# A change to a kernel

A Trainium2 kernel in Tile. Each change is traced through the code before it is run; then its result is given, and at the end why.

## The inputs

From the reference program:

~~~python
kernel_name = 'mk_xattn_ffn_d2_seqx_r8_1f17cd'
~~~

The reference program's inputs, by name, type and shape:

~~~text
x: float32 [8, 128, 512]
ctx_4096: float32 [8, 128, 512]
mask_1x1xSxS2_ff0: float32 [1, 1, 128, 128]
L0_xattn_Wq: float32 [512, 512]
L0_xattn_bq: float32 [512]
L0_xattn_Wk: float32 [512, 512]
L0_xattn_bk: float32 [512]
L0_ffn_W: float32 [512, 512]
L0_ffn_b: float32 [512]
L0_ffn_A: float32 [64, 512]
L0_ffn_B: float32 [512, 64]
L0_ffn_gate_w: float32 [4, 512]
L0_ffn_gate_b: float32 [4]
L1_xattn_q_proj_w: float32 [4096, 512]
L1_xattn_k_proj_w: float32 [1024, 512]
L1_xattn_v_proj_w: float32 [1024, 512]
L1_xattn_o_proj_w: float32 [512, 4096]
L1_xattn_q_norm_w: float32 [128]
L1_xattn_k_norm_w: float32 [128]
L1_ffn_gate_w: int32 [512, 1792]
L1_ffn_gate_z: int32 [4, 1792]
L1_ffn_gate_s: float32 [4, 1792]
L1_ffn_up_w: int32 [512, 1792]
L1_ffn_up_z: int32 [4, 1792]
L1_ffn_up_s: float32 [4, 1792]
L1_ffn_down_w: int32 [1792, 512]
L1_ffn_down_z: int32 [14, 512]
L1_ffn_down_s: float32 [14, 512]
~~~

## The kernel

This version passes the check below.

~~~python
import math
from contextlib import ExitStack, nullcontext
import concourse.bass as bass
import concourse.tile as tile
from concourse import mybir
from concourse.masks import make_identity
from concourse._compat import with_exitstack
F32 = mybir.dt.float32
F32R = mybir.dt.float32r
I32 = mybir.dt.int32
AF = mybir.ActivationFunctionType
ALU = mybir.AluOpType
AX = mybir.AxisListType
PSUM = bass.MemoryType.PSUM
P = 128
D = 512
KT = D // P
NB = 8
HB = 4
TOK = HB * P
NG = 8
NREP = 4
HD = 128
SQ = 32
NQ = P // SQ
IC = 1792
NI = IC // P
LN_EPS = 1e-5
RMS_EPS = 1e-5
def f32(ap):
    return ap.bitcast(F32)
@with_exitstack
def tile_layers(ctx: ExitStack, tc: tile.TileContext, t, out: bass.AP):
    nc = tc.nc
    def pool(stack, name, bufs, space=None):
        kw = {"space": space} if space is not None else {}
        return stack.enter_context(tc.tile_pool(name=name, bufs=bufs, reuse_waits="tile", **kw))
    const = pool(ctx, "const", 1)
    stage = pool(ctx, "stage", 3)
    small = pool(ctx, "small", 3)
    big = pool(ctx, "big", 2)
    dram = ctx.enter_context(tc.tile_pool(name="dram", bufs=1, space=bass.MemoryType.DRAM))
    ident = const.tile([P, P], F32, name="ident")
    make_identity(nc, ident)
    nhalf = const.tile([P, 16], F32, name="nhalf")
    nc.vector.memset(nhalf, -0.5)
    def split_pool(h, lo, src):
        nc.gpsimd.tensor_scalar(h, src, 1.0, 1.0, ALU.mult, ALU.mult)
        nc.gpsimd.tensor_tensor(lo, src, f32(h), ALU.subtract)
    def split_fast(h, lo, src):
        nc.scalar.copy(h, src)
        nc.vector.tensor_tensor(lo, src, f32(h), ALU.subtract)
    def load_split(dram_ap, h, lo, split, n=D):
        s = stage.tile([P, D], F32, name="wstage")
        nc.sync.dma_start(s[:, :n], dram_ap)
        split(h, lo, s[:, :n])
    def mm3(o, ah, al, bh, bl, start, stop):
        nc.tensor.matmul(o, ah, bl, start=start, stop=False)
        nc.tensor.matmul(o, ah, bh, start=False, stop=False)
        nc.tensor.matmul(o, al, bh, start=False, stop=stop)
    def layernorm_x(x):
        st = small.tile([P, 6], F32, name="bnst")
        nc.vector.bn_stats(st, x)
        mv = small.tile([P, 2], F32, name="mv")
        nc.vector.bn_aggr(mv, st)
        rstd = small.tile([P, 1], F32, name="rstd")
        nc.gpsimd.tensor_scalar(rstd, mv[:, 1:2], 1.0, LN_EPS, ALU.mult, ALU.add)
        nc.gpsimd.tensor_tensor(rstd, rstd, nhalf[:, 0:1], ALU.pow)
        xn = stage.tile([P, D], F32, name="xn", bufs=2)
        nc.vector.tensor_scalar(xn, x, mv[:, 0:1], rstd, ALU.subtract, ALU.mult)
        return xn
    def layernorm_t(xn, nh, nl, cols, ps_tr, extra=None, tag="tr"):
        tp = ps_tr.tile([P, KT, P], F32, name=tag)
        for k in range(KT):
            nc.tensor.transpose(tp[:, k, :], xn[:, k * P : (k + 1) * P], ident)
        nc.scalar.copy(nh[:, :, cols], tp)
        nc.vector.tensor_tensor(nl[:, :, cols], tp, f32(nh[:, :, cols]), ALU.subtract)
        if extra is not None:
            nc.scalar.copy(extra[:, :, cols], tp)
    def layernorm_T(hf, ps_tr, extra=None):
        nh = big.tile([P, KT, TOK], F32R, name="xnT_h")
        nl = big.tile([P, KT, TOK], F32R, name="xnT_l")
        for b in range(HB):
            layernorm_t(layernorm_x(xs[hf][:, b, :]), nh, nl, slice(b * P, (b + 1) * P), ps_tr, extra)
        return nh, nl
    xs = [const.tile([P, HB, D], F32, name=f"xs{hf}") for hf in range(2)]
    s0 = ctx.enter_context(ExitStack())
    cpool = pool(s0, "cpool", 1)
    kvp = pool(s0, "kvp", 2)
    w0 = pool(s0, "w0", 1)
    l0 = pool(s0, "l0", 1)
    cTh = [cpool.tile([P, KT, TOK], F32R, name=f"cT_h{hf}") for hf in range(2)]
    cTl = [cpool.tile([P, KT, TOK], F32R, name=f"cT_l{hf}") for hf in range(2)]
    def load_ctxT(hf, split):
        for k in range(KT):
            load_split(
                t["ctxT"][k * P : (k + 1) * P, hf * TOK : (hf + 1) * TOK],
                cTh[hf][:, k, :], cTl[hf][:, k, :], split,
            )
    ps_tr = pool(s0, "ps_tr", 2, PSUM)
    ps_s = pool(s0, "ps_s", 1, PSUM)
    ps_kv = pool(s0, "ps_kv", 3, PSUM)
    ps_mm = pool(s0, "ps_mm", 2, PSUM)
    wts = {}
    def tile_w0(nm):
        wts[nm] = tuple(
            w0.tile([P, KT, D], F32R, name=("wq0_" if nm == "WqT" else "wkf0_") + p) for p in "hl"
        )
    tile_w0("WqT")
    tile_w0("WkT")
    def load_w0(nm, split):
        h, lo = wts[nm]
        for k in range(KT):
            load_split(t[nm][k * P : (k + 1) * P, :], h[:, k, :], lo[:, k, :], split)
    bq_sb = w0.tile([P, KT], F32, name="bq_sb")
    bk_sb = w0.tile([P, KT], F32, name="bk_sb")
    b0 = w0.tile([P, D], F32, name="b0")
    gb = w0.tile([P, 4], F32, name="gb")
    ag = w0.tile([P, KT, P], F32, name="ag")
    bTh, bTl = (w0.tile([P, D], F32R, name=f"bT_{p}") for p in "hl")
    nc.vector.memset(ag[:, :, 68:128], 0.0)
    scale0 = 1.0 / math.sqrt(D)
    def proj_T(w, src, bias, dst):
        for j in range(KT):
            ps = ps_mm.tile([P, TOK], F32, name="mm")
            cols = slice(j * P, (j + 1) * P)
            for k in range(KT):
                mm3(
                    ps, w[0][:, k, cols], w[1][:, k, cols], src[0][:, k, :], src[1][:, k, :],
                    k == 0, k == KT - 1,
                )
            nc.scalar.activation(dst[:, j, :], ps, AF.Identity, bias=bias[:, j : j + 1])
    def layer0(hf):
        xt = xs[hf]
        xn = layernorm_T(hf, ps_tr)
        kT = l0.tile([P, KT, TOK], F32, name="k0T", bufs=2)
        proj_T(wts["WkT"], (cTh[hf], cTl[hf]), bk_sb, kT)
        yield
        qT = l0.tile([P, KT, TOK], F32, name="qx", bufs=2)
        proj_T(wts["WqT"], xn, bq_sb, qT)
        yield
        sp = ps_s.tile([P, HB, P], F32, name="s")
        for b in range(HB):
            cols = slice(b * P, (b + 1) * P)
            for j in range(KT):
                nc.tensor.matmul(
                    sp[:, b, :], qT[:, j, cols], kT[:, j, cols], start=(j == 0), stop=(j == KT - 1)
                )
        nm = small.tile([P, HB], F32, name="nm")
        nc.vector.tensor_reduce(nm, sp, AX.X, ALU.max, negate=True)
        nms = l0.tile([P, HB], F32, name="nms")
        nc.vector.tensor_scalar(nms, nm, scale0, None, ALU.mult)
        pr = l0.tile([P, HB, P], F32, name="p0")
        sm = small.tile([P, HB], F32, name="sm")
        for b in range(HB):
            nc.scalar.activation(
                pr[:, b, :], sp[:, b, :], AF.Exp, bias=nms[:, b : b + 1], scale=scale0,
                accum_out=sm[:, b : b + 1],
            )
        rs = small.tile([P, HB], F32, name="rs")
        nc.vector.reciprocal(rs, sm)
        yield
        tp = ps_tr.tile([P, HB, P], F32, name="tr")
        for b in range(HB):
            nc.tensor.transpose(tp[:, b, :], pr[:, b, :], ident)
        pTh = l0.tile([P, HB, P], F32R, name="p0T")
        pTl = l0.tile([P, HB, P], F32, name="p0").bitcast(F32R)
        nc.scalar.copy(pTh, tp)
        nc.vector.tensor_tensor(pTl, tp, f32(pTh), ALU.subtract)
        for b in range(HB):
            ch, cl = (l0.tile([P, D], F32R, name=f"cn_{p}", bufs=1) for p in "hl")
            load_split(t["ctx"][hf * HB + b], ch, cl, split_pool)
            ps = ps_mm.tile([P, D], F32, name="mm")
            mm3(ps, pTh[:, b, :], pTl[:, b, :], ch, cl, True, True)
            nc.vector.scalar_tensor_tensor(
                xt[:, b, :], ps, rs[:, b : b + 1], xt[:, b, :], ALU.mult, ALU.add
            )
        yield
        xf = l0.tile([P, KT, TOK], F32, name="qx", bufs=2)
        nh, nl = layernorm_T(hf, ps_tr, xf)
        for b in range(HB):
            nc.gpsimd.tensor_tensor(xt[:, b, :], xt[:, b, :], b0, ALU.add)
        yield
        agp = ps_s.tile([P, HB, P], F32, name="s")
        for b in range(HB):
            cols = slice(b * P, (b + 1) * P)
            for k in range(KT):
                nc.tensor.matmul(
                    agp[:, b, :], xf[:, k, cols], ag[:, k, :], start=(k == 0), stop=(k == KT - 1)
                )
        gs = l0.tile([P, HB, 4], F32, name="gs")
        nc.vector.tensor_tensor(
            gs, agp[:, :, 64:68], gb.unsqueeze(1).to_broadcast([P, HB, 4]), ALU.add
        )
        gm = l0.tile([P, HB], F32, name="gm")
        nc.vector.tensor_reduce(gm, gs, AX.X, ALU.max)
        ge = l0.tile([P, HB, 4], F32, name="ge")
        nc.vector.tensor_tensor(ge, gs, gm.unsqueeze(2).to_broadcast([P, HB, 4]), ALU.subtract)
        nc.scalar.activation(ge, ge, AF.Exp)
        gsum = l0.tile([P, HB], F32, name="gsum")
        nc.vector.tensor_reduce(gsum, ge, AX.X, ALU.add)
        nc.vector.reciprocal(gsum, gsum)
        nc.vector.tensor_tensor(ge, ge, gsum.unsqueeze(2).to_broadcast([P, HB, 4]), ALU.mult)
        top = l0.tile([P, HB], F32, name="top")
        nc.vector.tensor_reduce(top, ge, AX.X, ALU.max)
        rtop = l0.tile([P, HB], F32, name="rtop")
        nc.vector.reciprocal(rtop, top)
        fac = l0.tile([P, HB, 4], F32, name="fac")
        nc.vector.tensor_tensor(fac[:, :, 0], top, rtop, ALU.mult)
        hi = l0.tile([P, HB, 4], F32, name="ghi")
        lo_ = l0.tile([P, HB, 4], F32, name="glo")
        nc.vector.tensor_copy(hi[:, :, 3], gs[:, :, 3])
        nc.vector.tensor_tensor(hi[:, :, 2], gs[:, :, 2], gs[:, :, 3], ALU.max)
        nc.vector.tensor_tensor(hi[:, :, 1], gs[:, :, 1], hi[:, :, 2], ALU.max)
        nc.vector.tensor_copy(lo_[:, :, 1], gs[:, :, 0])
        nc.vector.tensor_tensor(lo_[:, :, 2], gs[:, :, 1], lo_[:, :, 1], ALU.max)
        nc.vector.tensor_tensor(lo_[:, :, 3], gs[:, :, 2], lo_[:, :, 2], ALU.max)
        nc.vector.tensor_tensor(fac[:, :, 1:4], hi[:, :, 1:4], lo_[:, :, 1:4], ALU.is_gt)
        nc.vector.tensor_tensor(
            fac[:, :, 1:4], fac[:, :, 1:4], fac[:, :, 0:1].to_broadcast([P, HB, 3]), ALU.mult
        )
        hm = l0.tile([P, HB, P], F32, name="p0")
        for j, (a, z) in enumerate(((0, 8), (8, 16), (16, 32), (32, 64))):
            nc.vector.tensor_tensor(
                hm[:, :, 64 + a : 64 + z], agp[:, :, a:z], fac[:, :, j : j + 1].to_broadcast([P, HB, z - a]),
                ALU.mult,
            )
        nc.scalar.copy(hm[:, :, 0:64].bitcast(F32R), hm[:, :, 64:128])
        nc.vector.tensor_tensor(
            hm[:, :, 64:128].bitcast(F32R), hm[:, :, 64:128], hm[:, :, 0:64], ALU.subtract
        )
        yield
        tp = ps_tr.tile([P, HB, P], F32, name="tr")
        for b in range(HB):
            nc.tensor.transpose(tp[:, b, :], hm[:, b, :], ident)
        hmT = l0.tile([P, HB, P], F32R, name="p0T")
        nc.scalar.copy(hmT, tp)
        wh, wl = wts["WT"]
        for b in range(HB):
            cols = slice(b * P, (b + 1) * P)
            ps = ps_mm.tile([P, D], F32, name="mm")
            for k in range(KT):
                mm3(ps, nh[:, k, cols], nl[:, k, cols], wh[:, k, :], wl[:, k, :], k == 0, False)
            nc.tensor.matmul(ps, hmT[:, b, :], bTl, start=False, stop=False)
            nc.tensor.matmul(ps, hmT[:, b, :], bTh, start=False, stop=True)
            nc.vector.tensor_tensor(xt[:, b, :], ps, xt[:, b, :], ALU.add)
    wk_st, cT_st = (l0.tile([P, KT, TOK], F32, name="qx", bufs=2) for _ in range(2))
    wq_st = l0.tile([P, KT, TOK], F32, name="k0T", bufs=2)
    for k in range(KT):
        rows = slice(k * P, (k + 1) * P)
        nc.sync.dma_start(cT_st[:, k, :], t["ctxT"][rows, 0:TOK])
        nc.sync.dma_start(wk_st[:, k, :], t["WkT"][rows, :])
    for b in range(HB):
        nc.sync.dma_start(xs[0][:, b, :], t["x"][b])
    nc.sync.dma_start(bk_sb, t["bk"])
    nc.sync.dma_start(bq_sb, t["bq"])
    for k in range(KT):
        nc.sync.dma_start(wq_st[:, k, :], t["WqT"][k * P : (k + 1) * P, :])
    h, lo = wts["WkT"]
    for k in range(KT):
        split_fast(cTh[0][:, k, :], cTl[0][:, k, :], cT_st[:, k, :])
        split_fast(h[:, k, :], lo[:, k, :], wk_st[:, k, :])
    h, lo = wts["WqT"]
    for k in range(KT):
        (split_pool if k > 1 else split_fast)(h[:, k, :], lo[:, k, :], wq_st[:, k, :])
    A, B = layer0(0), layer0(1)
    next(A)
    load_ctxT(1, split_pool)
    for b in range(HB):
        nc.sync.dma_start(xs[1][:, b, :], t["x"][HB + b])
    nc.sync.dma_start(b0, t["ffn_b"].to_broadcast([P, D]))
    nc.sync.dma_start(gb, t["gate_b"].to_broadcast([P, 4]))
    nc.sync.dma_start(ag[:, :, 0:64], t["AT"].rearrange("(k p) r -> p k r", p=P))
    nc.sync.dma_start(ag[:, :, 64:68], t["gwT"].rearrange("(k p) r -> p k r", p=P))
    bs = stage.tile([P, D], F32, name="wstage")
    nc.sync.dma_start(bs[0:64, :], t["BT"])
    nc.sync.dma_start(bs[64:128, :], t["BT"])
    split_pool(bTh, bTl, bs)
    next(B)
    next(A)
    tile_w0("WT")
    load_w0("WT", split_pool)
    next(B)
    done = False
    order = [A, B]
    while order:
        for it in list(order):
            try:
                next(it)
            except StopIteration:
                order.remove(it)
    def rms_factor(ssq, n, kind):
        ms = small.tile([P, 4], F32, name="ms" + kind)
        nc.gpsimd.tensor_scalar(ms[:, :n], ssq, 1.0 / HD, RMS_EPS, ALU.mult, ALU.add)
        r = small.tile([P, 4], F32, name="rr" + kind)
        nc.gpsimd.tensor_tensor(r[:, :n], ms[:, :n], nhalf[:, :n], ALU.pow)
        return r
    wqn = const.tile([P, HD], F32, name="wqn")
    wkn = const.tile([P, HD], F32, name="wkn")
    nc.sync.dma_start(wqn, t["qnw"].to_broadcast([P, HD]))
    nc.sync.dma_start(wkn, t["knw"].to_broadcast([P, HD]))
    nc.vector.scalar_tensor_tensor(wkn, wkn, 1.0 / math.sqrt(HD), wqn, ALU.mult, ALU.mult)
    kT_d, v_d = {}, {}
    for g in range(NG):
        for hf in range(2):
            kT_d[g, hf] = dram.tile([P, NQ, HB * SQ], F32, name=f"kT_d{g}_{hf}")
            v_d[g, hf] = dram.tile([2, P, HB * HD], F32, name=f"v_d{g}_{hf}")
    def kv_group(g):
        wst = kvp.tile([P, KT, 2 * HD], F32, name="wkv", bufs=1)
        nc.sync.dma_start(wst, t["kvT"][g].rearrange("(k p) n -> p k n", p=P))
        wh, wl = (kvp.tile([P, KT, 2 * HD], F32R, name=f"wkv_{p}") for p in "hl")
        for k in range(KT):
            split_fast(wh[:, k, :], wl[:, k, :], wst[:, k, :])
        for hf in range(2):
            kn = kvp.tile([P, HB, HD], F32, name="kn", bufs=1)
            vh = kvp.tile([P, HB, HD], F32R, name="vh")
            vl = kvp.tile([P, HB, HD], F32R, name="vl")
            for b0_ in (0, 2):
                ps = ps_kv.tile([P, 2, 2 * HD], F32, name="kv")
                for i in range(2):
                    cols = slice((b0_ + i) * P, (b0_ + i + 1) * P)
                    for k in range(KT):
                        mm3(
                            ps[:, i, :], cTh[hf][:, k, cols], cTl[hf][:, k, cols], wh[:, k, :], wl[:, k, :],
                            k == 0, k == KT - 1,
                        )
                ssq = small.tile([P, 2], F32, name="kssq")
                for i in range(2):
                    junk = small.tile([P, HD], F32, name="junk", bufs=2)
                    nc.scalar.activation(junk, ps[:, i, 0:HD], AF.Square, accum_out=ssq[:, i : i + 1])
                bs = slice(b0_, b0_ + 2)
                nc.scalar.copy(vh[:, bs, :], ps[:, :, HD:])
                nc.vector.tensor_tensor(vl[:, bs, :], ps[:, :, HD:], f32(vh[:, bs, :]), ALU.subtract)
                rk = rms_factor(ssq, 2, "k")
                for i in range(2):
                    nc.vector.scalar_tensor_tensor(
                        kn[:, b0_ + i, :], ps[:, i, 0:HD], rk[:, i : i + 1], wkn, ALU.mult, ALU.mult
                    )
            nc.sync.dma_start(v_d[g, hf][0], f32(vh).rearrange("p b d -> p (b d)"))
            nc.sync.dma_start(v_d[g, hf][1], f32(vl).rearrange("p b d -> p (b d)"))
            kb = kvp.tile([P, NQ, HB, SQ], F32, name="kT", bufs=1)
            nc.vector.transpose(
                kb.rearrange("p j b a -> p b j a"), kn.rearrange("p b (j c) -> p b j c", c=SQ)
            )
            nc.sync.dma_start(kT_d[g, hf], kb.rearrange("p j b a -> p j (b a)"))
    for g in range(NG):
        kv_group(g)
    s0.close()
    mask_sb = const.tile([P, P], F32, name="mask_sb")
    sg_sb = const.tile([P, NI, KT], F32, name="sg_sb")
    su_sb = const.tile([P, NI, KT], F32, name="su_sb")
    sd_sb = const.tile([P, KT, NI], F32, name="sd_sb")
    nc.sync.dma_start(mask_sb, t["mask"])
    nc.sync.dma_start(sg_sb, t["gsT"].rearrange("(c p) g -> p c g", p=P))
    nc.sync.dma_start(su_sb, t["usT"].rearrange("(c p) g -> p c g", p=P))
    nc.sync.dma_start(sd_sb, t["dsT"].rearrange("(c p) g -> p c g", p=P))
    NE = 3
    LAG = 3
    fth = pool(ctx, "fth", NE)
    l1s = ctx.enter_context(ExitStack())
    pwo = pool(l1s, "pwo", 6)
    pv = pool(l1s, "pv", 3)
    pat = pool(l1s, "pat", 2)
    pk = pool(l1s, "pk", 3)
    wk = pool(l1s, "wk", 2)
    pst = pool(l1s, "pst", 5)
    pwq = pool(l1s, "pwq", 7)
    pp = l1s.enter_context(ExitStack())
    ps_tr = pool(pp, "ps_tr1", 2, PSUM)
    ps_s = pool(pp, "ps_s1", 2, PSUM)
    ps_o = pool(pp, "ps_o", 2, PSUM)
    ps_q = pool(pp, "ps_q", 2, PSUM)
    blocks = [(g, hf) for g in range(NG - 2) for hf in range(2)]
    blocks += [(NG - 2, 0), (NG - 1, 0), (NG - 1, 1), (NG - 2, 1)]
    wsets, wset = [], []
    for j, (g, hf) in enumerate(blocks):
        if j == 0 or blocks[j - 1][0] != g:
            wsets.append((g, HB * j))
        wset.append(len(wsets) - 1)
    NU = NG * NB
    INT0 = 12
    FILL = {61:3,62:4,63:7,64:4,65:12}
    wq, wo, kTt, vht, vlt = ({} for _ in range(5))
    qs, rqs, qTs, prs, pTs, aTs = ({} for _ in range(6))
    staged = {}
    def load_dma(kind, v, k):
        g = wsets[v][0]
        w = staged[kind, v, k] = pst.tile([P, D], F32, name="wst")
        if kind == "q":
            src = t["qpT"][k * P : (k + 1) * P, g * D : (g + 1) * D]
        else:
            src = t["opT"][(g * NREP + k) * HD : (g * NREP + k + 1) * HD, :]
        nc.sync.dma_start(w, src)
    def load_cut(kind, v, k):
        h, lo = ((pwq if kind == "q" else pwo).tile([P, D], F32R, name=f"w{kind}_{p}") for p in "hl")
        (split_pool if v else split_fast)(h, lo, staged.pop((kind, v, k)))
        (wq if kind == "q" else wo)[v, k] = (h, lo)
    def kv_load(g, hf):
        queue = nc.scalar if (g, hf) == blocks[0] else nc.sync
        kTt[g, hf] = pk.tile([P, NQ, HB, SQ], F32, name="kT")
        for k in range(NQ):
            queue.dma_start(
                kTt[g, hf][k * SQ : (k + 1) * SQ].rearrange("p i b a -> p i (b a)"),
                kT_d[g, hf][:, k, :].rearrange("(i c) e -> c i e", c=SQ),
            )
        for i, (d, p) in enumerate(((vht, "h"), (vlt, "l"))):
            d[g, hf] = pv.tile([P, HB, HD], F32R, name=f"v{p}")
            queue.dma_start(f32(d[g, hf]).rearrange("p b d -> p (b d)"), v_d[g, hf][i])
    def q_stage(u):
        j, i = divmod(u, HB)
        v, cols = wset[j], slice(i * P, (i + 1) * P)
        nh, nl = xn1[blocks[j][1]]
        ps = ps_q.tile([P, D], F32, name="mm")
        for k in range(KT):
            mm3(ps, nh[:, k, cols], nl[:, k, cols], *wq[v, k], k == 0, k == KT - 1)
        q = wk.tile([P, D], F32, name="q")
        nc.scalar.copy(q, ps)
        ssq = small.tile([P, NREP], F32, name="qssq")
        for r in range(NREP):
            junk = wk.tile([P, HD], F32, name="junkq", bufs=2)
            nc.scalar.activation(
                junk, ps[:, r * HD : (r + 1) * HD], AF.Square, accum_out=ssq[:, r : r + 1]
            )
        qs[u] = q
        rqs[u] = rms_factor(ssq, NREP, "q")
    def qT_stage(u):
        tp = ps_tr.tile([P, NREP, P], F32, name="tr")
        for r in range(NREP):
            nc.tensor.transpose(tp[:, r, :], qs[u][:, r * HD : (r + 1) * HD], ident)
        qTs[u] = wk.tile([P, NREP, P], F32, name="qT", bufs=9)
        nc.scalar.copy(qTs[u], tp)
    last_s = [None]
    def s_stage(u):
        j, i = divmod(u, HB)
        sp = ps_s.tile([P, NREP, P], F32, name="s")
        for r in range(NREP):
            last_s[0] = nc.tensor.matmul(
                sp[:, r, :], qTs[u][:, r, :], kTt[blocks[j]][:, :, i, :], start=True, stop=True
            )
        for r in range(NREP):
            nc.vector.scalar_tensor_tensor(
                sp[:, r, :], sp[:, r, :], rqs[u][:, r : r + 1], mask_sb, ALU.mult, ALU.add
            )
        nm = small.tile([P, NREP], F32, name="nm")
        nc.vector.tensor_reduce(nm, sp, AX.X, ALU.max, negate=True)
        pr = pat.tile([P, NREP, P], F32, name="pr", bufs=3)
        sm = small.tile([P, NREP], F32, name="sm")
        for r in range(NREP):
            nc.scalar.activation(
                pr[:, r, :], sp[:, r, :], AF.Exp, bias=nm[:, r : r + 1], accum_out=sm[:, r : r + 1]
            )
        rs = small.tile([P, NREP], F32, name="rs")
        nc.vector.reciprocal(rs, sm)
        nc.gpsimd.tensor_tensor(pr, pr, rs.unsqueeze(2).to_broadcast([P, NREP, P]), ALU.mult)
        prs[u] = pr
    def pT_stage(u):
        tp = ps_tr.tile([P, NREP, P], F32, name="tr")
        for r in range(NREP):
            nc.tensor.transpose(tp[:, r, :], prs[u][:, r, :], ident)
        ph, pl = (pat.tile([P, NREP, P], F32R, name=f"pT_{p}") for p in "hl")
        nc.scalar.copy(ph, tp)
        nc.vector.tensor_tensor(pl, tp, f32(ph), ALU.subtract)
        pTs[u] = (ph, pl)
    def av_stage(u):
        j, i = divmod(u, HB)
        av = ps_o.tile([P, NREP, P], F32, name="o")
        mm3(av, vht[blocks[j]][:, i, :], vlt[blocks[j]][:, i, :], *pTs[u], True, True)
        ah, al = (pat.tile([P, NREP, P], F32R, name=f"aT_{p}") for p in "hl")
        nc.scalar.copy(ah, av)
        nc.vector.tensor_tensor(al, av, f32(ah), ALU.subtract)
        aTs[u] = (ah, al)
    def o_stage(u):
        j, i = divmod(u, HB)
        hf = blocks[j][1]
        ah, al = aTs[u]
        po = ps_o.tile([P, D], F32, name="o")
        for r in range(NREP):
            mm3(po, ah[:, r, :], al[:, r, :], *wo[wset[j], r], r == 0, r == NREP - 1)
        nc.vector.tensor_tensor(xs[hf][:, i, :], po, xs[hf][:, i, :], ALU.add)
    wint = {
        (m, c): dram.tile([P, D], F32, name=f"wint_{m}{c}") for m in ("gate", "up", "down") for c in range(NI)
    }
    def int_dma(m, c):
        wi, zi = (
            wk.tile([P, NREP, P], F32, name="qT", bufs=9).bitcast(I32).rearrange("p r c -> p (r c)")
            for _ in range(2)
        )
        staged[m, c] = (wi, zi)
        if m == "down":
            nc.sync.dma_start(wi, t["down_w"][c * P : (c + 1) * P, :])
            nc.sync.dma_start(zi, t["down_z"][c : c + 1, :].to_broadcast([P, D]))
        else:
            cols = slice(c * P, (c + 1) * P)
            nc.sync.dma_start(
                wi.rearrange("p (g c) -> p g c", c=P), t[m + "_w"][:, cols].rearrange("(g p) c -> p g c", p=P)
            )
            nc.sync.dma_start(
                zi.rearrange("p (g c) -> p g c", c=P), t[m + "_z"][:, cols].unsqueeze(0).to_broadcast([P, KT, P])
            )
    def int_sub(m, c):
        wi, zi = staged.pop((m, c))
        nc.vector.tensor_tensor(wi.bitcast(F32R), wi, zi, ALU.subtract)
        nc.sync.dma_start(wint[m, c], wi.bitcast(F32))
    early, et = {}, {}
    def spare(p):
        return pwq.tile([P, D], F32R, name=f"wq_{p}")
    def early_w(m, c):
        et[m, c] = spare("h" if m == "gate" else "l")
        nc.sync.dma_start(f32(et[m, c]), wint[m, c])
    def early_unit(m, g, c):
        if n >= NU - 1 and g % 2:
            ps = ps_s.tile([P, NREP, P], F32, name="s").rearrange("p r c -> p (r c)")
        else:
            ps = ps_q.tile([P, D], F32, name="mm")
        nh, nl = xn2[0]
        w = et[m, c][:, g * P : (g + 1) * P]
        nc.tensor.matmul(ps, w, nl[:, g, :], start=True, stop=False)
        nc.tensor.matmul(ps, w, nh[:, g, :], start=False, stop=True)
        s = (sg_sb if m == "gate" else su_sb)[:, c, g : g + 1]
        if g % 2 == 0:
            et[m, c, g] = wk.tile([P, NREP, P], F32, name="qT", bufs=9).rearrange("p r c -> p (r c)")
            nc.scalar.activation(et[m, c, g], ps, AF.Copy, scale=s)
        else:
            d = et[m, c, g - 1]
            if (m, g) in (("gate",3),("up",3)):
                a2 = wk.tile([P, NREP, P], F32, name="qT", bufs=9).rearrange("p r c -> p (r c)")
                nc.scalar.activation(a2, ps, AF.Copy, scale=s)
                nc.gpsimd.tensor_tensor(d, d, a2, ALU.add)
            else:
                nc.vector.scalar_tensor_tensor(d, ps, s, d, ALU.mult, ALU.add)
        if g == 3:
            nc.gpsimd.tensor_tensor(et[m, c, 0], et[m, c, 0], et[m, c, 2], ALU.add)
            if m == "gate":
                th = early[c] = fth.tile([P, TOK], F32, name="the")
                nc.scalar.activation(th, et[m, c, 0], AF.Tanh, scale=0.5)
                nc.vector.scalar_tensor_tensor(th, th, 1.0, et[m, c, 0], ALU.add, ALU.mult)
            else:
                th = early[c]
                nc.vector.scalar_tensor_tensor(th, th, 0.5, et[m, c, 0], ALU.mult, ALU.mult)
    tasks = {}
    def at(n, fn, *a):
        tasks.setdefault(n, []).append((fn, a))
    for v, (g, u0) in enumerate(wsets):
        for k in range(KT):
            at(u0 - 10 + k, load_dma, "q", v, k)
            at(u0 - 8 + k, load_cut, "q", v, k)
            at(u0 - 6 + k, load_dma, "o", v, k)
            at(u0 - 4 + k, load_cut, "o", v, k)
    for j, (g, hf) in enumerate(blocks):
        at(HB * j - 5, kv_load, g, hf)
    for i in range(3 * NI):
        m, c = ("gate", "up", "down")[i % 3], i // 3
        at(INT0 + i, int_dma, m, c)
        at(INT0 + 2 + i, int_sub, m, c)
    EW0 = min(FILL) - 2
    for c in range(NE):
        for m in ("gate", "up"):
            at(EW0 + c, early_w, m, c)
    fill = [(m, g, c) for c in range(NE) for m in ("gate", "up") for g in range(KT)]
    def filler(n, k):
        m = FILL.get(n, 0)
        for _ in range(m * (k + 1) // 6 - m * k // 6):
            if fill:
                early_unit(*fill.pop(0))
    xn2, xnb = {}, {}
    norms = {}
    for b in range(NB):
        norms[NU - (3 if b < HB else 1) * HB + b % HB] = b
    xn1 = [layernorm_T(hf, ps_tr) for hf in range(2)]
    for n in range(-10, NU + 3):
        for k, (fn, off) in enumerate((
            (qT_stage, 2), (s_stage, 1), (pT_stage, 0), (q_stage, 3), (av_stage, 0), (o_stage, -1)
        )):
            if 0 <= n + off < NU:
                hold = fn is q_stage and -1 <= n < 1
                with tc.issue_after(last_s[0].ins) if hold else nullcontext():
                    fn(n + off)
            filler(n, k)
        for fn, a in tasks.get(n, []):
            fn(*a)
        for b in [b for u, b in norms.items() if u == n - (4 if b < HB else 2)]:
            hf, i = divmod(b, HB)
            if i == 0:
                xn2[hf] = tuple(big.tile([P, KT, TOK], F32R, name=f"xnT_{p}") for p in "hl")
            layernorm_t(xnb[b], *xn2[hf], slice(i * P, (i + 1) * P), ps_q, tag="mm")
        b = norms.get(n - 1)
        if b is not None:
            xnb[b] = layernorm_x(xs[b // HB][:, b % HB, :])
    l1s.close()
    fh = pool(ctx, "fh", LAG)
    fa = pool(ctx, "fa", 1)
    fp = pool(ctx, "fp", 2)
    fw = pool(ctx, "fw", 3)
    ps_f = pool(ctx, "ps_f", 4, PSUM)
    acc = fa.tile([P, KT, 2, TOK], F32, name="acc")
    def weights(m, c):
        wf = fw.tile([P, D], F32R, name=f"wf_{m}")
        nc.sync.dma_start(f32(wf), wint[m, c])
        return wf
    def unit(eng, wf, g, rhs, s, dst, first, hs=(0, 1)):
        ps = ps_f.tile([P, 2, TOK], F32, name="f")
        w = wf[:, g * P : (g + 1) * P]
        for hf in hs:
            rh, rl = rhs(hf)
            nc.tensor.matmul(ps[:, hf, :], w, rl, start=True, stop=False)
            nc.tensor.matmul(ps[:, hf, :], w, rh, start=False, stop=True)
        sl = slice(hs[0], hs[-1] + 1)
        ps, dst = ps[:, sl, :], dst[:, sl, :]
        if first:
            nc.scalar.activation(dst, ps, AF.Copy, scale=s)
        elif eng == "A":
            a2 = fa.tile([P, 2, TOK], F32, name="tmp", bufs=2)[:, sl, :]
            nc.scalar.activation(a2, ps, AF.Copy, scale=s)
            nc.gpsimd.tensor_tensor(dst, dst, a2, ALU.add)
        else:
            nc.vector.scalar_tensor_tensor(dst, ps, s, dst, ALU.mult, ALU.add)
    def late(c):
        return nc.vector if c == ORDER[-1] else nc.gpsimd
    hts, wfs, gu, ths = {}, {}, {}, {}
    def up_unit(m, g, c):
        s_sb = sg_sb if m == "gate" else su_sb
        if g == 0:
            wfs[m] = weights(m, c)
        if g % 2 == 0:
            gu[m, g] = fp.tile([P, 2, TOK], F32, name=f"{m}{g}", bufs=2)
        unit(
            "V", wfs[m], g, lambda hf: (xn2[hf][0][:, g, :], xn2[hf][1][:, g, :]),
            s_sb[:, c, g : g + 1], gu[m, g - g % 2], g % 2 == 0, (1,) if c < NE else (0, 1),
        )
    def part(ap, c):
        return ap[:, 1:, :] if c < NE else ap
    def merge(m, c):
        a, b = (part(gu[m, g], c) for g in (0, 2))
        late(c).tensor_tensor(a, a, b, ALU.add)
    def silu(c):
        ga = part(gu["gate", 0], c)
        ths[c] = fh.tile([P, 2, TOK], F32, name="th", bufs=3)
        th = part(ths[c], c)
        nc.scalar.activation(th, ga, AF.Silu)
    def gated(c):
        th = ths.pop(c)
        tp = part(th, c)
        nc.vector.tensor_tensor(tp, tp, part(gu["up", 0], c), ALU.mult)
        hh, hl = (fh.tile([P, 2, TOK], F32R, name=f"h_{p}") for p in "hl")
        if c < NE and c != ORDER[-1]:
            nc.scalar.copy(hh[:, 0, :], early[c])
        nc.scalar.copy(part(hh, c), tp)
        hts[c] = (th, hh, hl)
    def rest(c):
        th, hh, hl = hts[c]
        if c < NE and c != ORDER[-1]:
            late(c).tensor_tensor(hl[:, 0, :], early[c], f32(hh[:, 0, :]), ALU.subtract)
        late(c).tensor_tensor(part(hl, c), part(th, c), part(f32(hh), c), ALU.subtract)
    def on_act(c):
        i = ORDER.index(c)
        return (1,3) if i==11 else (3,)
    def down_unit(o, c, hs=None, eng=None):
        if o == 0 and hs != (1,):
            wfs["down", c] = weights("down", c)
        hh, hl = first_h if hs == (0,) else hts[c][1:]
        if eng is None:
            eng = "A" if o in on_act(c) else "V"
        unit(
            eng, wfs["down", c], o, lambda hf: (hh[:, hf, :], hl[:, hf, :]),
            sd_sb[:, o, c : c + 1], acc[:, o], c == ORDER[0], hs or (0, 1),
        )
    first_h = []
    def first_half():
        c = ORDER[-1]
        first_h.extend(fh.tile([P, 1, TOK], F32R, name=f"h1_{p}", bufs=1) for p in "hl")
        nc.scalar.copy(first_h[0][:, 0, :], early[c])
        nc.gpsimd.tensor_tensor(first_h[1][:, 0, :], early[c], f32(first_h[0][:, 0, :]), ALU.subtract)
    ORDER = [3,0,4,1,5]+list(range(6,14))+[2]
    for i in range(NI - NE):
        O_ = [NE + i] + list(range(NE))[i * NE // (NI - NE) : (i + 1) * NE // (NI - NE)]
    DOWN = {i: (i - LAG,) for i in range(LAG, NI + LAG)}
    def emit(seq, i):
        c = ORDER[i] if i < NI else NI
        for it in seq.split():
            k, j = it[0], it[1:]
            if k in "gu" and c < NI:
                m = "gate" if k == "g" else "up"
                merge(m, c) if j == "m" else up_unit(m, int(j), c)
            elif k == "a":
                down_unit(int(j), ORDER[-1], (0,), AE[int(j)])
            elif k == "d":
                for p in DOWN.get(i, ()):
                    down_unit(int(j), ORDER[p])
            elif k in "SHL" and c < NI:
                {"S": silu, "H": gated, "L": rest}[k](c)
    AE, BE = "VAVA", "VAVA"
    for i in range(NI - 1):
        if i == NI - 3:
            first_half()
        emit("g0 d0 g2 g1 u0 g3 gm d1 u2 u1 d3 d2 u3 um S H L", i)
    with tc.manual_schedule(engines={mybir.EngineType.DVE}):
        emit("g0 d0 a0 g2 g1 a1 u0 g3 gm a2 u2 u1 S a3 u3 um H d1 L d3 d2", NI - 1)
        for i in range(NI, NI + LAG - 1):
            emit("d0 d1 d2 d3", i)
        for o in range(KT):
            down_unit(o, ORDER[-1], (1,), BE[o])
        for hf in range(2):
            xt = xs[hf]
            for b in range(0, HB, 2):
                tp = ps_f.tile([P, 2, TOK], F32, name="f")
                for i in range(2):
                    cols = slice((b + i) * P, (b + i + 1) * P)
                    for o in range(KT):
                        nc.tensor.transpose(tp[:, i, o * P : (o + 1) * P], acc[:, o, hf, cols], ident)
                for i in range(2):
                    nc.vector.tensor_tensor(xt[:, b + i, :], tp[:, i, :], xt[:, b + i, :], ALU.add)
                    nc.sync.dma_start(out[hf * HB + b + i], xt[:, b + i, :])
def kernel(**inputs):
    import numpy as np
    import concourse.bacc as bacc
    from concourse.bass_utils import run_bass_kernel_spmd
    g = {k: np.asarray(v) for k, v in inputs.items()}
    kp = g["L1_xattn_k_proj_w"].T.reshape(D, NG, HD)
    vp = g["L1_xattn_v_proj_w"].T.reshape(D, NG, HD)
    lay = {
        "x": g["x"],
        "ctx": g["ctx_4096"],
        "ctxT": g["ctx_4096"].reshape(NB * P, D).T,
        "mask": g["mask_1x1xSxS2_ff0"].reshape(P, P),
        "WqT": g["L0_xattn_Wq"].T,
        "WkT": g["L0_xattn_Wk"].T,
        "bq": g["L0_xattn_bq"].reshape(KT, P).T,
        "bk": g["L0_xattn_bk"].reshape(KT, P).T,
        "WT": g["L0_ffn_W"].T,
        "ffn_b": g["L0_ffn_b"].reshape(1, D),
        "AT": g["L0_ffn_A"].T,
        "BT": g["L0_ffn_B"].T,
        "gwT": g["L0_ffn_gate_w"].T,
        "gate_b": g["L0_ffn_gate_b"].reshape(1, 4),
        "qpT": g["L1_xattn_q_proj_w"].T,
        "kvT": np.concatenate([kp, vp], axis=2).transpose(1, 0, 2),
        "opT": g["L1_xattn_o_proj_w"].T,
        "qnw": g["L1_xattn_q_norm_w"].reshape(1, HD),
        "knw": g["L1_xattn_k_norm_w"].reshape(1, HD),
        "gate_w": g["L1_ffn_gate_w"],
        "gate_z": g["L1_ffn_gate_z"],
        "gsT": g["L1_ffn_gate_s"].T,
        "up_w": g["L1_ffn_up_w"],
        "up_z": g["L1_ffn_up_z"],
        "usT": g["L1_ffn_up_s"].T,
        "down_w": g["L1_ffn_down_w"],
        "down_z": g["L1_ffn_down_z"],
        "dsT": g["L1_ffn_down_s"].T,
    }
    lay = {k: np.ascontiguousarray(v) for k, v in lay.items()}
    nc = bacc.Bacc("TRN2", target_bir_lowering=False, num_devices=1)
    aps, arrays = {}, {}
    for k, a in lay.items():
        arrays[f"in_{k}"] = a
        aps[k] = nc.dram_tensor(f"in_{k}", a.shape, mybir.dt.from_np(a.dtype), kind="ExternalInput").ap()
    o = nc.dram_tensor("out_0", (NB, P, D), F32, kind="ExternalOutput").ap()
    with tile.TileContext(nc, schedule_with_timeline_sim=True) as tc:
        tile_layers(tc, aps, o)
    r = run_bass_kernel_spmd(nc, [arrays], core_ids=[0])
    return r.results[0]["out_0"]
~~~

## The check

Each version is built for the chip and then run in the instruction-level simulator with its race detector on. The run must end, and the outputs must be finite and agree with the reference within bounds. A version can fail by a data race, a semaphore race, a deadlock, NaN or inf, wrong values, a read of memory that it has not written, or a refusal by the build. The simulator fills memory that was never written with NaN and refuses most reads of bytes that still belong to an earlier tile. Tile gives a tile its slot at its first write; tiles of one tag take their slots in the order in which the code first writes them, while other ready work may be reordered; a deadlock over slots is found when the kernel is built.

## Change 1, to the kernel above

~~~diff
--- before.py
+++ after.py
@@ -345,12 +345,12 @@
             nc.sync.dma_start(kT_d[g, hf], kb.rearrange("p j b a -> p j (b a)"))
     for g in range(NG):
         kv_group(g)
+        if g == NG - 3:
+            xn1 = [layernorm_T(hf, ps_tr) for hf in range(2)]
     s0.close()
-    mask_sb = const.tile([P, P], F32, name="mask_sb")
     sg_sb = const.tile([P, NI, KT], F32, name="sg_sb")
     su_sb = const.tile([P, NI, KT], F32, name="su_sb")
     sd_sb = const.tile([P, KT, NI], F32, name="sd_sb")
-    nc.sync.dma_start(mask_sb, t["mask"])
     nc.sync.dma_start(sg_sb, t["gsT"].rearrange("(c p) g -> p c g", p=P))
     nc.sync.dma_start(su_sb, t["usT"].rearrange("(c p) g -> p c g", p=P))
     nc.sync.dma_start(sd_sb, t["dsT"].rearrange("(c p) g -> p c g", p=P))
@@ -358,13 +358,16 @@
     LAG = 3
     fth = pool(ctx, "fth", NE)
     l1s = ctx.enter_context(ExitStack())
-    pwo = pool(l1s, "pwo", 6)
+    pwo = pool(l1s, "pwo", 8)
     pv = pool(l1s, "pv", 3)
     pat = pool(l1s, "pat", 2)
     pk = pool(l1s, "pk", 3)
     wk = pool(l1s, "wk", 2)
     pst = pool(l1s, "pst", 5)
     pwq = pool(l1s, "pwq", 7)
+    mask_sb = wk.tile([P, NQ, P], F32, name="mask_sb", bufs=1)
+    for r in range(NREP):
+        nc.sync.dma_start(mask_sb[r * SQ : (r + 1) * SQ], t["mask"].rearrange("(i a) c -> a i c", a=SQ))
     pp = l1s.enter_context(ExitStack())
     ps_tr = pool(pp, "ps_tr1", 2, PSUM)
     ps_s = pool(pp, "ps_s1", 2, PSUM)
@@ -379,9 +382,9 @@
         wset.append(len(wsets) - 1)
     NU = NG * NB
     INT0 = 12
-    FILL = {61:3,62:4,63:7,64:4,65:12}
+    FILL = {60: 3, 61: 4, 62: 7, 63: 4, 64: 12}
     wq, wo, kTt, vht, vlt = ({} for _ in range(5))
-    qs, rqs, qTs, prs, pTs, aTs = ({} for _ in range(6))
+    qps, qss, rqs, qbs, q_d, qTs, sps, nms, sms, prs, tps, pTs, avs, aTs, pos = ({} for _ in range(15))
     staged = {}
     def load_dma(kind, v, k):
         g = wsets[v][0]
@@ -406,83 +409,104 @@
         for i, (d, p) in enumerate(((vht, "h"), (vlt, "l"))):
             d[g, hf] = pv.tile([P, HB, HD], F32R, name=f"v{p}")
             queue.dma_start(f32(d[g, hf]).rearrange("p b d -> p (b d)"), v_d[g, hf][i])
-    def q_stage(u):
+    def q_mm(u, ks):
         j, i = divmod(u, HB)
         v, cols = wset[j], slice(i * P, (i + 1) * P)
         nh, nl = xn1[blocks[j][1]]
-        ps = ps_q.tile([P, D], F32, name="mm")
-        for k in range(KT):
-            mm3(ps, nh[:, k, cols], nl[:, k, cols], *wq[v, k], k == 0, k == KT - 1)
-        q = wk.tile([P, D], F32, name="q")
-        nc.scalar.copy(q, ps)
-        ssq = small.tile([P, NREP], F32, name="qssq")
+        if ks[0] == 0:
+            qps[u] = ps_q.tile([P, D], F32, name="mm")
+        for k in ks:
+            mm3(qps[u], nh[:, k, cols], nl[:, k, cols], *wq[v, k], k == 0, k == KT - 1)
+    def q_ssq(u):
+        ssq = qss[u] = small.tile([P, NREP], F32, name="qssq")
         for r in range(NREP):
             junk = wk.tile([P, HD], F32, name="junkq", bufs=2)
             nc.scalar.activation(
-                junk, ps[:, r * HD : (r + 1) * HD], AF.Square, accum_out=ssq[:, r : r + 1]
-            )
-        qs[u] = q
-        rqs[u] = rms_factor(ssq, NREP, "q")
-    def qT_stage(u):
-        tp = ps_tr.tile([P, NREP, P], F32, name="tr")
-        for r in range(NREP):
-            nc.tensor.transpose(tp[:, r, :], qs[u][:, r * HD : (r + 1) * HD], ident)
-        qTs[u] = wk.tile([P, NREP, P], F32, name="qT", bufs=9)
-        nc.scalar.copy(qTs[u], tp)
-    last_s = [None]
-    def s_stage(u):
+                junk, qps[u][:, r * HD : (r + 1) * HD], AF.Square, accum_out=ssq[:, r : r + 1]
+            )
+    def q_rms(u):
+        rqs[u] = rms_factor(qss.pop(u), NREP, "q")
+    def q_turn(u):
+        q = wk.tile([P, NREP, HD], F32, name="q", bufs=1)
+        nc.vector.tensor_tensor(
+            q, qps.pop(u).rearrange("p (r d) -> p r d", d=HD),
+            rqs.pop(u).unsqueeze(2).to_broadcast([P, NREP, HD]), ALU.mult,
+        )
+        qb = qbs[u] = wk.tile([P, NQ, NREP, SQ], F32, name="qb")
+        nc.vector.transpose(
+            qb.rearrange("p j r a -> p r j a"), q.rearrange("p r (j c) -> p r j c", c=SQ)
+        )
+    def q_write(u):
+        q_d[u] = dram.tile([P, NQ, NREP * SQ], F32, name=f"q_d{u}")
+        nc.sync.dma_start(q_d[u], qbs.pop(u).rearrange("p j r a -> p j (r a)"))
+    def q_read(u):
+        qTs[u] = wk.tile([P, NQ, NREP * SQ], F32, name="qT", bufs=10)
+        for j in range(NQ):
+            nc.sync.dma_start(
+                qTs[u][j * SQ : (j + 1) * SQ], q_d[u][:, j, :].rearrange("(i c) e -> c i e", c=SQ)
+            )
+    def s_mm(u):
         j, i = divmod(u, HB)
-        sp = ps_s.tile([P, NREP, P], F32, name="s")
-        for r in range(NREP):
-            last_s[0] = nc.tensor.matmul(
+        sp = sps[u] = ps_s.tile([P, NQ, P], F32, name="s")
+        for r in range(NQ):
+            nc.tensor.matmul(
                 sp[:, r, :], qTs[u][:, r, :], kTt[blocks[j]][:, :, i, :], start=True, stop=True
             )
-        for r in range(NREP):
-            nc.vector.scalar_tensor_tensor(
-                sp[:, r, :], sp[:, r, :], rqs[u][:, r : r + 1], mask_sb, ALU.mult, ALU.add
-            )
-        nm = small.tile([P, NREP], F32, name="nm")
-        nc.vector.tensor_reduce(nm, sp, AX.X, ALU.max, negate=True)
-        pr = pat.tile([P, NREP, P], F32, name="pr", bufs=3)
-        sm = small.tile([P, NREP], F32, name="sm")
-        for r in range(NREP):
+    def s_max(u):
+        sp = sps[u]
+        nc.vector.tensor_tensor(sp, sp, mask_sb, ALU.add)
+        nms[u] = small.tile([P, NQ], F32, name="nm")
+        nc.vector.tensor_reduce(nms[u], sp, AX.X, ALU.max, negate=True)
+    def s_exp(u):
+        pr = prs[u] = pat.tile([P, NQ, P], F32, name="pr", bufs=3)
+        sm = sms[u] = small.tile([P, NQ], F32, name="sm")
+        for r in range(NQ):
             nc.scalar.activation(
-                pr[:, r, :], sp[:, r, :], AF.Exp, bias=nm[:, r : r + 1], accum_out=sm[:, r : r + 1]
-            )
-        rs = small.tile([P, NREP], F32, name="rs")
-        nc.vector.reciprocal(rs, sm)
-        nc.gpsimd.tensor_tensor(pr, pr, rs.unsqueeze(2).to_broadcast([P, NREP, P]), ALU.mult)
-        prs[u] = pr
-    def pT_stage(u):
-        tp = ps_tr.tile([P, NREP, P], F32, name="tr")
-        for r in range(NREP):
+                pr[:, r, :], sps[u][:, r, :], AF.Exp, bias=nms[u][:, r : r + 1], accum_out=sm[:, r : r + 1]
+            )
+    def s_norm(u):
+        rs = small.tile([P, NQ], F32, name="rs")
+        nc.vector.reciprocal(rs, sms[u])
+        pr = prs[u]
+        nc.gpsimd.tensor_tensor(pr, pr, rs.unsqueeze(2).to_broadcast([P, NQ, P]), ALU.mult)
+    def p_mm(u):
+        tp = tps[u] = ps_tr.tile([P, NQ, P], F32, name="tr")
+        for r in range(NQ):
             nc.tensor.transpose(tp[:, r, :], prs[u][:, r, :], ident)
-        ph, pl = (pat.tile([P, NREP, P], F32R, name=f"pT_{p}") for p in "hl")
-        nc.scalar.copy(ph, tp)
-        nc.vector.tensor_tensor(pl, tp, f32(ph), ALU.subtract)
-        pTs[u] = (ph, pl)
-    def av_stage(u):
+    def p_cut(u):
+        ph, pl = pTs[u] = tuple(pat.tile([P, NQ, P], F32R, name=f"pT_{p}") for p in "hl")
+        nc.scalar.copy(ph, tps[u])
+        nc.vector.tensor_tensor(pl, tps[u], f32(ph), ALU.subtract)
+    def av_mm(u):
         j, i = divmod(u, HB)
-        av = ps_o.tile([P, NREP, P], F32, name="o")
-        mm3(av, vht[blocks[j]][:, i, :], vlt[blocks[j]][:, i, :], *pTs[u], True, True)
-        ah, al = (pat.tile([P, NREP, P], F32R, name=f"aT_{p}") for p in "hl")
-        nc.scalar.copy(ah, av)
-        nc.vector.tensor_tensor(al, av, f32(ah), ALU.subtract)
-        aTs[u] = (ah, al)
-    def o_stage(u):
+        av = avs[u] = ps_o.tile([P, NQ, P], F32, name="o")
+        vh, vl = vht[blocks[j]][:, i, :], vlt[blocks[j]][:, i, :]
+        ph, pl = pTs[u]
+        nc.tensor.matmul(av, vl, ph, start=True, stop=False)
+        nc.tensor.matmul(av, vh, ph, start=False, stop=False)
+        nc.tensor.matmul(av, vh, pl, start=False, stop=True)
+    def av_cut(u):
+        ah, al = aTs[u] = tuple(pat.tile([P, NREP, P], F32R, name=f"aT_{p}") for p in "hl")
+        src = avs[u].rearrange("p i (r a) -> p r i a", a=SQ)
+        hp, lp = (x.rearrange("p r (i a) -> p r i a", a=SQ) for x in (ah, al))
+        nc.scalar.copy(hp, src)
+        nc.vector.tensor_tensor(lp, src, f32(hp), ALU.subtract)
+    def o_mm(u):
         j, i = divmod(u, HB)
-        hf = blocks[j][1]
         ah, al = aTs[u]
-        po = ps_o.tile([P, D], F32, name="o")
+        po = pos[u] = ps_o.tile([P, D], F32, name="o")
         for r in range(NREP):
             mm3(po, ah[:, r, :], al[:, r, :], *wo[wset[j], r], r == 0, r == NREP - 1)
-        nc.vector.tensor_tensor(xs[hf][:, i, :], po, xs[hf][:, i, :], ALU.add)
+    def o_add(u):
+        j, i = divmod(u, HB)
+        x = xs[blocks[j][1]][:, i, :]
+        nc.vector.tensor_tensor(x, pos[u], x, ALU.add)
     wint = {
         (m, c): dram.tile([P, D], F32, name=f"wint_{m}{c}") for m in ("gate", "up", "down") for c in range(NI)
     }
     def int_dma(m, c):
         wi, zi = (
-            wk.tile([P, NREP, P], F32, name="qT", bufs=9).bitcast(I32).rearrange("p r c -> p (r c)")
+            wk.tile([P, NREP, P], F32, name="qT", bufs=10).bitcast(I32).rearrange("p r c -> p (r c)")
             for _ in range(2)
         )
         staged[m, c] = (wi, zi)
@@ -508,7 +532,7 @@
         et[m, c] = spare("h" if m == "gate" else "l")
         nc.sync.dma_start(f32(et[m, c]), wint[m, c])
     def early_unit(m, g, c):
-        if n >= NU - 1 and g % 2:
+        if len(fill) < 10 and g % 2:
             ps = ps_s.tile([P, NREP, P], F32, name="s").rearrange("p r c -> p (r c)")
         else:
             ps = ps_q.tile([P, D], F32, name="mm")
@@ -518,12 +542,12 @@
         nc.tensor.matmul(ps, w, nh[:, g, :], start=False, stop=True)
         s = (sg_sb if m == "gate" else su_sb)[:, c, g : g + 1]
         if g % 2 == 0:
-            et[m, c, g] = wk.tile([P, NREP, P], F32, name="qT", bufs=9).rearrange("p r c -> p (r c)")
+            et[m, c, g] = wk.tile([P, NREP, P], F32, name="qT", bufs=10).rearrange("p r c -> p (r c)")
             nc.scalar.activation(et[m, c, g], ps, AF.Copy, scale=s)
         else:
             d = et[m, c, g - 1]
             if (m, g) in (("gate",3),("up",3)):
-                a2 = wk.tile([P, NREP, P], F32, name="qT", bufs=9).rearrange("p r c -> p (r c)")
+                a2 = wk.tile([P, NREP, P], F32, name="qT", bufs=10).rearrange("p r c -> p (r c)")
                 nc.scalar.activation(a2, ps, AF.Copy, scale=s)
                 nc.gpsimd.tensor_tensor(d, d, a2, ALU.add)
             else:
@@ -538,24 +562,24 @@
                 th = early[c]
                 nc.vector.scalar_tensor_tensor(th, th, 0.5, et[m, c, 0], ALU.mult, ALU.mult)
     tasks = {}
-    def at(n, fn, *a):
-        tasks.setdefault(n, []).append((fn, a))
+    def at(n, kind, fn, *a):
+        tasks.setdefault((n, kind), []).append((fn, a))
     for v, (g, u0) in enumerate(wsets):
         for k in range(KT):
-            at(u0 - 10 + k, load_dma, "q", v, k)
-            at(u0 - 8 + k, load_cut, "q", v, k)
-            at(u0 - 6 + k, load_dma, "o", v, k)
-            at(u0 - 4 + k, load_cut, "o", v, k)
+            at(u0 - 10 + k, "load", load_dma, "q", v, k)
+            at(u0 - 8 + k, "cut", load_cut, "q", v, k)
+            at(u0 - 6 + k, "load", load_dma, "o", v, k)
+            at(u0 - 4 + k, "cut", load_cut, "o", v, k)
     for j, (g, hf) in enumerate(blocks):
-        at(HB * j - 5, kv_load, g, hf)
+        at(HB * j - 5, "load", kv_load, g, hf)
     for i in range(3 * NI):
         m, c = ("gate", "up", "down")[i % 3], i // 3
-        at(INT0 + i, int_dma, m, c)
-        at(INT0 + 2 + i, int_sub, m, c)
+        at(INT0 + i, "int", int_dma, m, c)
+        at(INT0 + 2 + i, "sub", int_sub, m, c)
     EW0 = min(FILL) - 2
     for c in range(NE):
         for m in ("gate", "up"):
-            at(EW0 + c, early_w, m, c)
+            at(EW0 + c, "load", early_w, m, c)
     fill = [(m, g, c) for c in range(NE) for m in ("gate", "up") for g in range(KT)]
     def filler(n, k):
         m = FILL.get(n, 0)
@@ -566,26 +590,38 @@
     norms = {}
     for b in range(NB):
         norms[NU - (3 if b < HB else 1) * HB + b % HB] = b
-    xn1 = [layernorm_T(hf, ps_tr) for hf in range(2)]
-    for n in range(-10, NU + 3):
-        for k, (fn, off) in enumerate((
-            (qT_stage, 2), (s_stage, 1), (pT_stage, 0), (q_stage, 3), (av_stage, 0), (o_stage, -1)
-        )):
-            if 0 <= n + off < NU:
-                hold = fn is q_stage and -1 <= n < 1
-                with tc.issue_after(last_s[0].ins) if hold else nullcontext():
-                    fn(n + off)
-            filler(n, k)
-        for fn, a in tasks.get(n, []):
-            fn(*a)
-        for b in [b for u, b in norms.items() if u == n - (4 if b < HB else 2)]:
+    ROUND = [
+        (1, s_mm), (3, q_rms), (0, p_cut), (4, q_mm, (0,)), (1, s_max), (0, av_mm), "int", (2, q_read),
+        (0, av_cut), (3, q_turn), (4, q_mm, (1, 2, 3)), (1, s_exp), "load", (3, q_write), "cut", "sub",
+        (0, o_mm), (1, s_norm), (4, q_ssq), (1, p_mm), (0, o_add),
+    ]
+    def round_(n):
+        k = 0
+        for it in ROUND:
+            if isinstance(it, str):
+                for fn, a in tasks.get((n, it), []):
+                    fn(*a)
+            elif 0 <= n + it[0] < NU:
+                it[1](n + it[0], *it[2:])
+            if not isinstance(it, str) and it[1] in (s_mm, s_max, av_mm, s_exp, o_mm, p_mm):
+                filler(n, k)
+                k += 1
+        for b in [b for u, b in norms.items() if u == n - (3 if b < HB else 1)]:
             hf, i = divmod(b, HB)
             if i == 0:
                 xn2[hf] = tuple(big.tile([P, KT, TOK], F32R, name=f"xnT_{p}") for p in "hl")
             layernorm_t(xnb[b], *xn2[hf], slice(i * P, (i + 1) * P), ps_q, tag="mm")
-        b = norms.get(n - 1)
+        b = norms.get(n)
         if b is not None:
             xnb[b] = layernorm_x(xs[b // HB][:, b % HB, :])
+    FIRST, LAST = 1, 51
+    for n in range(-10, FIRST):
+        round_(n)
+    with tc.manual_schedule():
+        for n in range(FIRST, LAST):
+            round_(n)
+    for n in range(LAST, NU + 2):
+        round_(n)
     l1s.close()
     fh = pool(ctx, "fh", LAG)
     fa = pool(ctx, "fa", 1)
~~~

### Trace

1. The hunks in order.
- `xn1` is built after `kv_group(NG - 3)`, on the first `ps_tr` and the `big` slots. `mask_sb` leaves `const`.
- `pwo` goes from 6 to 8. `mask_sb` becomes a [P, NQ, P] tile of `wk`, bufs=1, filled by four DMAs.
- `FILL` moves one round earlier, and the dictionaries grow from six to fifteen.
- The q path becomes matmul, square sums, `q_rms`, `q_turn` (32x32 transposes), a DRAM trip through `q_d`, and `qT` with bufs 10.
- Scores, softmax, AV and output stages are split; scores now use the (r a) partition layout.
- `early_unit` picks `ps_s` by `len(fill) < 10`.
- Tasks carry a kind, `ROUND` gives the order, norm offsets change, rounds 1 to 50 sit in `tc.manual_schedule()`, and `issue_after` goes.

2. Does the moved `xn1` see final data? `xs` is finished by the layer-0 generators, which are exhausted before `kv_group(0)`. `kv_group` never touches `xs` or `big`, and the first `o_add` comes later. The tag `tr` in the first `ps_tr` has two slots, each read straight after its transposes. Closed.

3. q layout. `q_turn` gives q[32i+a, r, 32j+c]. The block transpose writes qb[32i+c, j, r, a]. `q_write` stores it as q_d[(i c), j, (r a)]. `q_read` fills partitions 32j..32j+31 from `"(i c) e -> c i e"`, shape [32, 4, 128] on both sides, so qT[32j+c, i, 32r+a] = q[32i+a, r, 32j+c]. All four j are written, hence all 128 partitions. The dimension order matches `kTt`. Closed.

4. Scores. `sp[:, i, :]` has partition 32r+a and 128 keys. The mask must be mask[32i+a, key] there. `mask_sb[r*32+a, i, c]` comes from `"(i a) c -> a i c"` for each r in 0..3: correct and fully written. The RMS factor was applied in `q_turn`, before the mask, as needed; `wkn` still holds both weights and 1/sqrt(HD). `s_max` adds in place with one PSUM input and one SBUF input, fp32: legal.

5. AV. `tp[:, i, :]` is [key, (r a)] and `av` is [d, i, (r a)]. `av_cut` reads `"p i (r a) -> p r i a"` and writes `"p r (i a)"`, so ah[:, r, 32i+a] is token 32i+a of head r, which `o_mm` expects. The patterns have three free dims, and the Trainium skill's page on DVE scalar operands names the tensor_tensor layout as three 3-D patterns. With the partition carried separately, three fit. The product terms are vl·ph, vh·ph, vh·pl with start on the first only: the same sum. Closed.

6. SBUF, bytes per partition in the layer-1 phase.
- `const`: 512 + 64 + 16384 + 1024 + 672 = 18656.
- `stage`: 6144 + 4096 = 10240. `small`: 12 tags x 96 + 1024 = 2176. `big`: 32768. `fth`: 6144. Subtotal 69984.
- `pwo` 32768, `pv` 12288, `pat` 6144 + 8192 + 8192 = 22528, `pk` 6144.
- `wk`: q 2048, qb 4096, qT 20480, junkq 1024, mask 2048 = 29696.
- `pst` 10240, `pwq` 28672. Subtotal 142336.
The total is 212320. The SBUF page's 224 − 16 KiB is 212992. It fits by a few hundred bytes, assuming `make_identity` keeps no tile of its own.

7. PSUM. `ps_tr`, `ps_s`, `ps_o`, `ps_q` hold 2 banks each, 8 in all. For `mm`: in round n `q_mm(n+4)` takes one slot while `q_turn(n+3)` frees the other later in that round: two live. `s` is freed by `s_exp` in its own round. `tr` lives from `p_mm(n+1)` to `p_cut` of the next round. `o` alternates AV and output. No third tile is needed.

8. `pwq`, 7 slots. The fourth `q` cut of a set is at u0−5 and takes the slot of the earlier set's k=0, last read by `q_mm(u0-1)` in round u0−5, before `"cut"`. For u0=48, 52, 60 these are rounds 43, 47, 55: each closes. `early_w` at 58..60 takes slots released by round 55. `pwo` with 8 reuses two sets back, idle by then.

9. `wst`, 5 slots. `"load"` now precedes `"cut"`, so each stream holds three at a load. For u0=48 the o loads are rounds 42..45; for u0=52 the q loads are also 42..45. Is the demand six? Round 42: o0, q0. Round 43: o1, q1. Round 44: o2 is fifth, q2 is sixth, and needs o0, whose cut comes later in round 44. Round 45: q3 likewise needs o1, cut later there. Both lie in the manual region.

10. Does that wait close a cycle? The q2 DMA heads the sync queue; `split_pool` of o0 is on GpSimd. Ahead of it on GpSimd stands `q_rms(47)`, which needs `q_ssq(47)` from round 43. The cut needs a `pwo` slot, free, and o0's data, loaded in round 42. `q_read(46)` was issued before the load. In round 45, `q_rms(48)` needs `q_mm(48)`; PE ahead of that needs nothing issued after q2 on sync. With order kept per engine the wait ends. `manual_schedule(engines={...DVE})` in the tail suggests order per engine; a global program order would deadlock at q2. The printed lines do not settle this.

11. `qT`, 10 slots. Round n: `int_dma` pairs from n−2, n−1, n make six, since `"sub"` follows; `qT(n+1)` was consumed by `s_mm` at the round's start, then `q_read(n+2)` makes seven. Fits.

12. Other per-engine orders in the manual rounds. `q_write(n+3)` needs `q_turn(n+3)`, listed before it; `q_read(n+2)` needs the preceding round's write; `s_norm` follows `s_exp`; `p_mm` follows `s_norm`; `o_mm` follows `av_cut`. Each producer precedes its consumer. Round 1 finds its inputs made in rounds ≤ 0. `q_d` is a Tile DRAM tile, so the read waits on the write's semaphore rather than queue order.

13. Norms. b=0 has u=52: `o_add(52)` precedes `layernorm_x` at the end of round 52; `layernorm_t` runs at 55. `xn2[0]` takes `xn1[0]`'s slot, last read by `q_mm(55)` in round 51. b=4..7 run in rounds 60..63 and 61..64; `xn2[1]` at 61 follows `q_mm(63)` in round 59. `xn` has two slots and wants three at round 54. That is outside manual rounds; vector and PE work may be reordered, and the wait goes forward to b=0's transposes, whose `ps_q` slots are independent of it. The distance of three rounds is unchanged.

14. Filler. The six counted entries are `s_mm`, `s_max`, `av_mm`, `s_exp`, `o_mm`, `p_mm`, so k runs 0..5. Counts 3+4+7+4+6 use all 24 by round 64 of 65. Units start at 60, after `xn2[0]` is complete (58) and the first `early_w` (58). `ps_s` is used from the 15th unit, round 63, after `s_mm(63)` in round 62. Closed.

15. Weighing. Layouts, PSUM, data orders and names close. The riskiest new access is q2's `wst` DMA in round 44, closed by `split_pool` of o0 on another engine; next come the few hundred bytes of SBUF headroom. Neither is certain to fail. The forecast is a pass, with a slot deadlock at build as the leading alternative.

Verdict before the run: it passes the check (chance of passing: 75 in 100).

### Result

The version passed the check. It also gave the right result on a Trainium2 chip.

## Why change 1 passed

A near version deadlocked:

~~~text
DeadlockException: Deadlock detected!
Tile wo_h_3667 (needed by I-3669, InstTensorScalarPtr from kernel.py::48) is waiting for a slot of tag 'wo_h' (without tag= or offset=, a tile's tag is its name) of pool 'pwo' (bufs=6); all of that tag's slots are held by wo_h_2886, wo_h_2924, wo_h_2967, wo_h_3033, wo_h_3485, wo_h_3576.
If the tiles on a line above must be live at the same time, raise bufs= for their tag or give some of them another tag.
  line 793, in kernel: with tile.TileContext(nc, schedule_with_timeline_sim=True) as tc:
~~~

From that version to this one:

~~~diff
--- before.py
+++ after.py
@@ -359,5 +359,5 @@
     fth = pool(ctx, "fth", NE)
     l1s = ctx.enter_context(ExitStack())
-    pwo = pool(l1s, "pwo", 6)
+    pwo = pool(l1s, "pwo", 8)
     pv = pool(l1s, "pv", 3)
     pat = pool(l1s, "pat", 2)
@@ -533,5 +533,5 @@
         nc.sync.dma_start(f32(et[m, c]), wint[m, c])
     def early_unit(m, g, c):
-        if len(fill) < 8 and g % 2:
+        if len(fill) < 10 and g % 2:
             ps = ps_s.tile([P, NREP, P], F32, name="s").rearrange("p r c -> p (r c)")
         else:
~~~

The riskiest place is the `wo` slots inside `tc.manual_schedule()`. Set v's k-th o cut is issued in round u0-4+k, and `"cut"` stands before `(0, o_mm)` and `(1, s_norm)` in `ROUND`.

With 6 slots, cut k=2 (round u0-2) reuses the slot of the earlier set's k=0. `o_mm(u0-1)` still reads that one in round u0-1. The blocked `split_pool` stands on GpSimd ahead of `s_norm(u0-1)`, which feeds `p_mm`, `av_mm` and that `o_mm`: a cycle, if GpSimd keeps the written order.

The near version's message names tag `wo_h`, `bufs=6`, six holders and a waiting InstTensorScalarPtr, which fits the first instruction of `split_pool`. Which round I-3669 belongs to is likely, not named.

`pwo = pool(l1s, "pwo", 8)` makes (v, k) reuse (v-2, k). The tightest case is u0=52: the set before last ends with `o_mm(47)` in round 47, and its slots are retaken by cuts in rounds 48 to 51.

The kernel before the change also had 6 and read the slot later, in `o_stage` of round u0. It had no manual schedule there, so ready GpSimd work could pass the blocked cut. The rule comes from the message and the code's order.

The trace in hindsight. The forecast was right. Step 8 decides it: "`pwo` with 8 reuses two sets back, idle by then". That is true, but it gives no rounds, does not say what 6 would do, and the closing step ranks another tag, `wst`, as riskiest.

Step 14 is false in "`ps_s` is used from the 15th unit". That unit has g=2, and the test also needs `g % 2`; the 16th is the first, still in round 63.

Step 10 rested on a guess about manual order. The result settles that the sixth `wst` load in rounds 44 and 45 does not deadlock. Step 6's total of 212320 recounts, and its assumption about `make_identity` did no harm: the build found room. The chip run gave the right result.

To carry over. When rounds are put under a manual schedule, recount each tag's slots against the written order: a cut must not reuse a tile whose last reader depends on work queued behind that cut on the same engine.
